# A change to a kernel

A Trainium2 kernel in Tile for eight cores. Each change is traced through the code before it is run; then its result is given, and at the end why.

## The inputs

From the reference program:

~~~python
kernel_name = 'mk_decoder_postln_d1_seqx_r8_1b9ce9'
~~~

The reference program's inputs, by name, type and shape, before any split over the cores:

~~~text
x: bfloat16 [32, 64, 512]
ctx_4096: bfloat16 [32, 64, 512]
mask_BxSxS2_ff1: bfloat16 [32, 64, 64]
L0_attn_Wq: bfloat16 [512, 512]
L0_attn_bq: bfloat16 [512]
L0_attn_Wk: bfloat16 [512, 512]
L0_attn_bk: bfloat16 [512]
L0_attn_Wv: bfloat16 [512, 512]
L0_attn_bv: bfloat16 [512]
L0_attn_Wo: bfloat16 [512, 512]
L0_attn_bo: bfloat16 [512]
L0_xattn_wq: bfloat16 [512, 4096]
L0_xattn_wk: bfloat16 [512, 1024]
L0_xattn_wv: bfloat16 [512, 1024]
L0_xattn_wo: bfloat16 [4096, 512]
L0_ffn_gate_w: bfloat16 [16, 512]
L0_ffn_bias: bfloat16 [16]
L0_ffn_Wg: bfloat16 [16, 256, 512]
L0_ffn_Wu: bfloat16 [16, 256, 512]
L0_ffn_Wd: bfloat16 [16, 512, 256]
L0_ffn_Sg: bfloat16 [256, 512]
L0_ffn_Su: bfloat16 [256, 512]
L0_ffn_Sd: bfloat16 [512, 256]
~~~

## The kernel

This version passes the check below. Lines that stand in the diff are not repeated here, as marked.

~~~python
import math
import numpy as np
import ml_dtypes
import concourse.bass as bass
import concourse.tile as tile
from concourse import mybir
BF = mybir.dt.bfloat16
F32 = mybir.dt.float32
AF = mybir.ActivationFunctionType
ALU = mybir.AluOpType
AX = mybir.AxisListType
ALL = [list(range(8))]
CORES = ("core_a", "core_b", "hbm")
NEG = -1e30
EPS = 1e-5
def input_shard_spec():
    s = (CORES, None, None)
    return {
        "x": s,
        "ctx_4096": s,
        "mask_BxSxS2_ff1": s,
        "L0_ffn_Wg": s,
        "L0_ffn_Wu": s,
        "L0_ffn_Wd": s,
    }
def _tables():
    bf = ml_dtypes.bfloat16
    ident = np.eye(128, dtype=np.float32)
    q = np.arange(128)[:, None] % 64
    k = np.arange(64)[None, :]
    causal = np.where(k <= q, 0.0, NEG).astype(np.float32)
    inv = 1.0 / 10000.0 ** (np.arange(0, 128, 2, dtype=np.float32) / 128)
    ang = inv[:, None].astype(np.float32) * np.arange(64, dtype=np.float32)[None, :]
    cos = np.concatenate([np.cos(ang)] * 2, 0)
    sin = np.concatenate([np.sin(ang)] * 2, 0)
    cb = np.concatenate([ident, causal, cos, sin], 1).astype(bf)
    par = (np.arange(128) // 16) % 2
    cf = np.concatenate([ident, (par == 0)[:, None], (par == 1)[:, None]], 1).astype(np.float32)
    return cb, cf
def bc(ap, dim, n):
    ap = ap.unsqueeze(dim)
    sh = list(ap.shape)
    sh[dim] = n
    return ap.broadcast_to(sh)
def kernel(tc, ins, outs):
    nc = tc.nc
    ins = {k: v[tuple(slice(None) for _ in v.shape)] for k, v in ins.items()}
    outs = [o[tuple(slice(None) for _ in o.shape)] for o in outs]
    V, S, P, G = nc.vector, nc.scalar, nc.tensor, nc.gpsimd
    cbn, cfn = _tables()
# ... lines 51 to 56 stand in the diff
        tc.sbuf_pool(name="act", bufs=1) as act,
# ... lines 58 to 71 stand in the diff
        cosT = cb[:, 192:256]
        sinT = cb[:, 256:320]
        nat = {}
# ... lines 75 to 84 stand in the diff
        nc.scalar.dma_start(out=bqk[0:4, :], in_=ins["L0_attn_bq"].rearrange("(o p) -> o p", p=128))
# ... lines 86 to 95 stand in the diff
        nc.sync.dma_start(out=wv[:], in_=ins["L0_xattn_wv"].rearrange("(c p) n -> p c n", p=128))
        mk = act.tile([128, 2, 64], BF, name="mk")
# ... lines 98 to 128 stand in the diff
                pt = ps("ptr", BF)
                v = pt[:, 0:ncol * n * 128].rearrange("p (c r) -> p c r", c=ncol)
# ... lines 131 to 153 stand in the diff
            mv = wkp.tile([128, 2], F32, tag="mv", name="mv")
            V.bn_aggr(mv[:], st[:])
            ve = wkp.tile([128, 1], F32, tag="ve", name="ve")
            V.tensor_scalar(ve[:], mv[:, 1:2], EPS, None, ALU.add)
# ... lines 158 to 263 stand in the diff
            S.copy(ra[:], Aps.rearrange("p (n h k) -> p n h k", n=n, h=2))
            S.copy(rb[:], Bps.rearrange("p (n h k) -> p n h k", n=n, h=2))
            t1 = wkp.tile([128, 8, 64], BF, tag="t1", name="t1", bufs=1)
            t2 = wkp.tile([128, 8, 64], BF, tag="t2", name="t2", bufs=1)
            t3 = wkp.tile([128, 8, 64], BF, tag="t3", name="t3", bufs=1)
            t4 = wkp.tile([128, 8, 64], BF, tag="t4", name="t4", bufs=1)
            av = ra[:].rearrange("p n h k -> p (n h) k")
            bv = rb[:].rearrange("p n h k -> p (n h) k")
# ... lines 272 to 440 stand in the diff
            V.tensor_scalar(sg[:], th[:], 0.5, 0.5, ALU.mult, ALU.add)
            V.tensor_tensor(sg[:], sg[:], ebf[:], ALU.add)
            m8 = wkp.tile([128, 8], F32, tag="m8", name="m8")
            V.max(m8[:], sg[:])
            s4 = wkp.tile([128, 1], F32, tag="s4", name="s4")
            V.reduce_sum(s4[:], m8[:, 0:4], axis=AX.X)
            V.tensor_scalar(s4[:], s4[:], 1e-20, None, ALU.add)
            r4 = wkp.tile([128, 1], F32, tag="r4", name="r4")
            V.reciprocal(r4[:], s4[:])
# ... lines 450 to 472 stand in the diff
                    o = mat * 256 + i * 128
                    for c in range(4):
                        P.matmul(gu[:, o:o + 128], ww[:, c, i * 128:(i + 1) * 128], x2T[:, t, c, :],
                                 start=(c == 0), stop=(c == 3))
# ... lines 477 to 496 stand in the diff
            yb = wkp.tile([128, 512], BF, tag="xb", name="yb")
            V.tensor_scalar(yb[:], xp[:], mv[:, 0:1], rs[:], ALU.subtract, ALU.mult)
            every = big.tile([128, 8, 512], BF, offset=(96 + 8 * t) * KB, name=f"every{t}")
            with tc.collective(replica_groups=ALL, shared_outs=[every[:]], sems=1) as cc:
# ... lines 501 to 503 stand in the diff
~~~

## The check

Each version is built for the chip and then run in the instruction-level simulator with its race detector on. The run must end, and the outputs must be finite and agree with the reference within bounds. A version can fail by a data race, a semaphore race, a deadlock, NaN or inf, wrong values, a read of memory that it has not written, or a refusal by the build. The simulator fills memory that was never written with NaN and refuses most reads of bytes that still belong to an earlier tile. Tile gives a tile its slot at its first write; tiles of one tag take their slots in the order in which the code first writes them, while other ready work may be reordered; a deadlock over slots is found when the kernel is built. The race detector takes semaphore waits and drains, with what follows from them, as order. Queue order serves between TensorE's matmuls and transposes, except in the row-tile case below; on another engine it does not order a compute instruction's write after an earlier compute instruction's read, whatever the distance. It also counts as data races, when nothing orders them, two engines on one PSUM bank and 32-partition quadrant, reads included; two matmuls from different row tiles of one tiling mode into one bank and quadrant; and two Pool instructions in which different Q7 cores both read or both write the same 16 partitions, the cores being counted from each operand's start partition. A wait on an engine's compute instruction covers its earlier compute instructions. Most reads of SBUF or PSUM bytes last written under another tensor's name are refused, padding included.

## Change 1, to the kernel above

~~~diff
--- before.py
+++ after.py
@@ -51,6 +51,7 @@
     cb_d = nc.inline_tensor(cbn, "const_bf")
     cf_d = nc.inline_tensor(cfn, "const_f32")
     KB = 1024
+    ET = mybir.EngineType
     with (
         tc.sbuf_pool(name="big", bufs=1) as big,
         tc.sbuf_pool(name="cst", bufs=1) as cst,
@@ -58,14 +59,15 @@
         tc.sbuf_pool(name="wk", bufs=2) as wkp,
         tc.psum_pool(name="ps", bufs=6) as psp,
         tc.psum_pool(name="acc", bufs=2) as accp,
+        tc.manual_schedule(engines={ET.PE, ET.DVE, ET.Activation, ET.Pool, ET.SP}),
     ):
         def ps(name="b", dt=F32):
             return psp.tile([128, 512] if dt == F32 else [128, 1024], dt, tag="ps", name=name)
+        xf = ins["x"].flatten_outer_dims()
+        cxf = ins["ctx_4096"].flatten_outer_dims()
         cb = cst.tile([128, 320], BF, name="cb")
         nc.sync.dma_start(out=cb[:], in_=cb_d[:, :])
         xn = big.tile([128, 2, 512], BF, offset=80 * KB, name="xn")
-        xf = ins["x"].flatten_outer_dims()
-        cxf = ins["ctx_4096"].flatten_outer_dims()
         nc.scalar.dma_start(out=xn[:], in_=xf.rearrange("(t p) d -> p t d", p=128))
         ident = cb[:, 0:128]
         causal = cb[:, 128:192]
@@ -75,10 +77,11 @@
         wT = {}
         for i, nm in enumerate(("q", "k", "v", "o")):
             wT[nm] = big.tile([128, 4, 512], BF, offset=i * 4 * KB, name="wT_" + nm)
-        for i, nm in enumerate(("q", "k", "v", "o")):
-            nt = big.tile([128, 4, 512], BF, offset=(16 + 4 * (i % 2)) * KB, name="nat_" + nm)
-            nc.sync.dma_start(out=nt[:], in_=ins["L0_attn_W" + nm].rearrange("(o p) d -> p o d", p=128))
-            nat[nm] = nt
+            nat[nm] = big.tile([128, 4, 512], BF, offset=(16, 20, 40, 44)[i] * KB, name="nat_" + nm)
+        def load_nat(nm):
+            nc.sync.dma_start(out=nat[nm][:], in_=ins["L0_attn_W" + nm].rearrange("(o p) d -> p o d", p=128))
+        load_nat("q")
+        load_nat("k")
         cf = cst.tile([128, 130], F32, name="cf")
         nc.scalar.dma_start(out=cf[:], in_=cf_d[:, :])
         bqk = cst.tile([8, 128], BF, name="bqk")
@@ -86,10 +89,12 @@
         nc.scalar.dma_start(out=bqk[4:8, :], in_=ins["L0_attn_bk"].rearrange("(o p) -> o p", p=128))
         bvb = cst.tile([128, 512], BF, name="bvb")
         nc.scalar.dma_start(out=bvb[:], in_=ins["L0_attn_bv"].partition_broadcast(128))
-        bob = cst.tile([128, 512], BF, name="bob")
+        bob = cst.tile([128, 512], BF, tag="bob", name="bob")
         nc.scalar.dma_start(out=bob[:], in_=ins["L0_attn_bo"].partition_broadcast(128))
+        load_nat("v")
+        load_nat("o")
         cx = big.tile([128, 2, 512], BF, offset=82 * KB, name="cx")
-        nc.scalar.dma_start(out=cx[:], in_=cxf.rearrange("(t p) d -> p t d", p=128))
+        nc.sync.dma_start(out=cx[:], in_=cxf.rearrange("(t p) d -> p t d", p=128))
         wk = big.tile([128, 4, 1024], BF, offset=24 * KB, name="wk")
         nc.sync.dma_start(out=wk[:], in_=ins["L0_xattn_wk"].rearrange("(c p) n -> p c n", p=128))
         wv = big.tile([128, 4, 1024], BF, offset=32 * KB, name="wv")
@@ -98,31 +103,32 @@
         nc.scalar.dma_start(
             out=mk[:], in_=ins["mask_BxSxS2_ff1"].flatten_outer_dims().rearrange("(t p) k -> p t k", p=128)
         )
-        gw = cst.tile([16, 512], BF, name="gw")
-        nc.scalar.dma_start(out=gw[:], in_=ins["L0_ffn_gate_w"][:, :])
         ebb = cst.tile([128, 16], BF, name="ebb")
         nc.scalar.dma_start(out=ebb[:], in_=ins["L0_ffn_bias"].partition_broadcast(128))
         wq = []
+        wqd = ins["L0_xattn_wq"].rearrange("(c p) n -> p c n", p=128)
         for g, off in enumerate((48, 56, 64, 72)):
-            w = big.tile([128, 4, 1024], BF, offset=off * KB, name=f"wq{g}")
-            wq.append(w)
-        wqd = ins["L0_xattn_wq"].rearrange("(c p) n -> p c n", p=128)
+            wq.append(big.tile([128, 4, 1024], BF, offset=off * KB, name=f"wq{g}"))
         def load_wq(g):
             nc.sync.dma_start(out=wq[g][:], in_=wqd[:, :, g * 1024:(g + 1) * 1024])
-        load_wq(0)
-        load_wq(1)
-        wo = big.tile([128, 32, 512], BF, offset=96 * KB, name="wo")
+        wod = ins["L0_xattn_wo"].rearrange("(h p) d -> p h d", p=128)
+        wos = [big.tile([128, 16, 512], BF, offset=96 * KB, name="wo0"), None]
+        def load_wo(i):
+            if i:
+                wos[1] = big.tile([128, 16, 512], BF, offset=112 * KB, name="wo1")
+            nc.sync.dma_start(out=wos[i][:], in_=wod[:, i * 16:(i + 1) * 16, :])
         myT = big.tile([128, 2, 3, 1024], BF, offset=134 * KB, name="myT")
         moe = [None, None]
         shw = big.tile([128, 3, 1024], BF, offset=128 * KB, name="shw")
+        def cpv(out, in_):
+            V.tensor_copy(out, in_)
+        def cps(out, in_):
+            S.copy(out, in_)
         evn = [0]
-        def evac(out, in_):
+        def alt(out, in_):
             evn[0] += 1
-            if evn[0] % 2:
-                V.tensor_copy(out, in_)
-            else:
-                S.copy(out, in_)
-        def transT(dst, src, nrow, ncol):
+            (cpv if evn[0] % 2 else cps)(out, in_)
+        def transT(dst, src, nrow, ncol, ev):
             per = 1024 // (ncol * 128)
             for r0 in range(0, nrow, per):
                 n = min(per, nrow - r0)
@@ -131,23 +137,15 @@
                 for c in range(ncol):
                     for r in range(n):
                         P.transpose(v[:, c, r * 128:(r + 1) * 128], src[:, r0 + r, c * 128:(c + 1) * 128], ident)
-                evac(dst[:, :, r0 * 128:(r0 + n) * 128], v)
+                ev(dst[:, :, r0 * 128:(r0 + n) * 128], v)
         xT = big.tile([128, 4, 256], BF, offset=84 * KB, name="xT")
-        transT(xT, xn, 2, 4)
-        pb = ps("pb", BF)
-        P.transpose(pb[:, 0:8], bqk[:, :], cb[0:8, 0:8])
+        xres = act.tile([128, 2, 512], F32, name="xres")
+        x1 = xres
+        x2 = xres
+        x1T = act.tile([128, 2, 4, 128], BF, name="x1T")
+        x2T = x1T
+        mh = cst.tile([128, 1], F32, name="mh")
         bcol = cst.tile([128, 8], F32, name="bcol")
-        V.tensor_copy(bcol[:], pb[:, 0:8])
-        for nm in ("q", "k", "v"):
-            transT(wT[nm], nat[nm], 4, 4)
-        xres = act.tile([128, 2, 512], F32, name="xres")
-        for t in range(2):
-            G.tensor_tensor(xres[:, t, :], xn[:, t, :], bob[:], ALU.add)
-        mh = cst.tile([128, 1], F32, name="mh")
-        G.memset(mh[:], -0.5)
-        x1 = xres
-        x1T = act.tile([128, 2, 4, 128], BF, name="x1T")
-        x2 = xres
         def ln_stats(src):
             st = wkp.tile([128, 6], F32, tag="st", name="st")
             V.bn_stats(st[:], src)
@@ -158,106 +156,124 @@
             rs = wkp.tile([128, 1], F32, tag="rs", name="rs")
             G.tensor_tensor(rs[:], ve[:], mh[:], ALU.pow)
             return mv, rs
-        def self_attn(t):
-            tok = slice(t * 128, (t + 1) * 128)
-            qps, kps, vps = ps("qps"), ps("kps"), ps("vps")
+        SA = [dict(), dict()]
+        so = lambda t, off: int((112 + 7.5 * t + off) * KB)
+        def s_q(t):
+            d = SA[t]
+            qps = ps("qps")
             for o in range(4):
                 for c in range(4):
-                    P.matmul(qps[:, o * 128:(o + 1) * 128], wT["q"][:, c, o * 128:(o + 1) * 128], xT[:, c, tok],
-                             start=(c == 0), stop=(c == 3))
-            qT = big.tile([128, 4, 128], BF, offset=int((96 + 12 * t + 0) * KB), name=f"qT{t}")
-            V.tensor_tensor(qT[:], qps[:].rearrange("p (o k) -> p o k", o=4),
-                            bc(bcol[:, 0:4], 2, 128), ALU.add)
+                    P.matmul(qps[:, o * 128:(o + 1) * 128], wT["q"][:, c, o * 128:(o + 1) * 128],
+                             xT[:, c, t * 128:(t + 1) * 128], start=(c == 0), stop=(c == 3))
+            d["qT"] = qT = big.tile([128, 4, 128], BF, offset=so(t, 0), name=f"qT{t}")
+            V.tensor_tensor(qT[:], qps[:].rearrange("p (o k) -> p o k", o=4), bc(bcol[:, 0:4], 2, 128), ALU.add)
+        def s_k(t):
+            d = SA[t]
+            kps = ps("kps")
             for o in range(4):
                 for c in range(4):
-                    P.matmul(kps[:, o * 128:(o + 1) * 128], wT["k"][:, c, o * 128:(o + 1) * 128], xT[:, c, tok],
-                             start=(c == 0), stop=(c == 3))
-            kT = big.tile([128, 4, 2, 64], BF, offset=int((96 + 12 * t + 1) * KB), name=f"kT{t}")
+                    P.matmul(kps[:, o * 128:(o + 1) * 128], wT["k"][:, c, o * 128:(o + 1) * 128],
+                             xT[:, c, t * 128:(t + 1) * 128], start=(c == 0), stop=(c == 3))
+            kT = big.tile([128, 4, 2, 64], BF, offset=so(t, 1), name=f"kT{t}")
             V.tensor_tensor(kT[:], kps[:].rearrange("p (o h k) -> p o h k", o=4, h=2),
                             bc(bc(bcol[:, 4:8], 2, 2), 3, 64), ALU.add)
-            kEO = big.tile([128, 4, 2, 2, 64], BF, offset=int((96 + 12 * t + 2) * KB), name=f"kEO{t}")
+            d["kEO"] = kEO = big.tile([128, 4, 2, 2, 64], BF, offset=so(t, 2), name=f"kEO{t}")
             for pr in range(2):
                 V.tensor_scalar(kEO[:, :, :, pr, :], kT[:], cf[:, 128 + pr:129 + pr], None, ALU.mult)
-            for c in range(4):
-                P.matmul(vps[:], xT[:, c, tok], wT["v"][:, c, :], start=(c == 0), stop=(c == 3))
-            Va = big.tile([128, 32, 17], BF, offset=int((96 + 12 * t + 4) * KB), name=f"Va{t}")
-            Vs = big.tile([128, 32, 17], BF, offset=int((96 + 12 * t + 5.5) * KB), name=f"Vs{t}")
+        def s_v(t):
+            d = SA[t]
+            vps = ps("vps")
+            for c in range(4):
+                P.matmul(vps[:], xT[:, c, t * 128:(t + 1) * 128], wT["v"][:, c, :], start=(c == 0), stop=(c == 3))
+            Va = d["Va"] = big.tile([128, 32, 17], BF, offset=so(t, 4), name=f"Va{t}")
+            Vs = d["Vs"] = big.tile([128, 32, 17], BF, offset=so(t, 5.25), name=f"Vs{t}")
             G.memset(Va[:, :, 16:17], 1.0)
             G.memset(Vs[:, :, 16:17], 1.0)
             V.tensor_tensor(Va[:, :, 0:16], vps[:].rearrange("p (h d) -> p h d", d=16),
                             bvb[:].rearrange("p (h d) -> p h d", d=16), ALU.add)
             S.copy(Vs[0:64, :, 0:16], Va[64:128, :, 0:16])
             S.copy(Vs[64:128, :, 0:16], Va[0:64, :, 0:16])
-            sc = []
-            for m in range(4):
-                s = ps("sc")
-                P.matmul(s[:].rearrange("p (h k) -> p h k", k=64), ident,
-                         bc(causal, 1, 8), start=True, stop=False, skip_group_check=True)
-                sc.append(s)
+        def s_sc(t, mm):
+            d = SA[t]
+            if mm == 0:
+                d["Pm"] = big.tile([128, 4, 8, 64], BF, offset=(40 + 4 * t) * KB, name=f"Pm{t}")
+                d["mx"] = wkp.tile([128, 4, 8], F32, tag="mx", name="mx")
+            qT, kEO, Pm, mx = d["qT"], d["kEO"], d["Pm"], d["mx"]
+            sc = {}
+            for m in (2 * mm, 2 * mm + 1):
+                sc[m] = ps("sc")
+                P.matmul(sc[m][:].rearrange("p (h k) -> p h k", k=64), ident, bc(causal, 1, 8),
+                         start=True, stop=False, skip_group_check=True)
             for c in range(4):
                 for hb in range(2):
-                    for m in range(4):
+                    for m in sc:
                         P.matmul(sc[m][hb * 64:(hb + 1) * 64, c * 128:(c + 1) * 128],
                                  qT[32 * m:32 * m + 32, c, hb * 64:(hb + 1) * 64],
                                  kEO[32 * m:32 * m + 32, c, hb, :, :].rearrange("p a k -> p (a k)"),
                                  start=False, stop=True, skip_group_check=True)
-            Pm = big.tile([128, 4, 8, 64], BF, offset=(40 + 4 * t) * KB, name=f"Pm{t}")
-            mx = wkp.tile([128, 4, 8], F32, tag="mx", name="mx")
-            for m in range(4):
+            for m in sc:
                 v = sc[m][:].rearrange("p (h k) -> p h k", k=64)
                 V.reduce_max(mx[:, m, :], v, axis=AX.X)
                 V.tensor_tensor(Pm[:, m], v, bc(mx[:, m, :], 2, 64), ALU.subtract)
                 S.activation(Pm[:, m], Pm[:, m], AF.Exp, scale=0.25)
-            PT = big.tile([128, 4, 4, 128], BF, offset=(88 + 4 * t) * KB, name=f"PT{t}")
-            for mm in range(2):
-                pt = ps("pt", BF)
-                for i in range(8):
-                    m, c = mm * 2 + i // 4, i % 4
-                    P.transpose(pt[:, i * 128:(i + 1) * 128],
-                                Pm[:, m, 2 * c:2 * c + 2, :].rearrange("p a k -> p (a k)"), ident)
-                evac(PT[:, 2 * mm:2 * mm + 2], pt[:].rearrange("p (m c k) -> p m c k", m=2, c=4))
-            att = big.tile([128, 512], BF, offset=int((96 + 12 * t + 7) * KB), name=f"att{t}")
-            ov = [ps("o0"), ps("o1")]
-            for m in range(4):
+        def s_tr(t, mm, ev):
+            d = SA[t]
+            if mm == 0:
+                d["PT"] = big.tile([128, 4, 4, 128], BF, offset=(88 + 4 * t) * KB, name=f"PT{t}")
+            Pm, PT = d["Pm"], d["PT"]
+            pt = ps("pt", BF)
+            for i in range(8):
+                m, c = mm * 2 + i // 4, i % 4
+                P.transpose(pt[:, i * 128:(i + 1) * 128],
+                            Pm[:, m, 2 * c:2 * c + 2, :].rearrange("p a k -> p (a k)"), ident)
+            ev(PT[:, 2 * mm:2 * mm + 2], pt[:].rearrange("p (m c k) -> p m c k", m=2, c=4))
+        def s_pv(t, mm):
+            d = SA[t]
+            if mm == 0:
+                d["ov"] = [ps("o0"), ps("o1")]
+            ov, PT = d["ov"], d["PT"]
+            for m in (2 * mm, 2 * mm + 1):
                 for c in range(4):
                     for hb in range(2):
                         for pr in range(2):
-                            vx = Va if pr == hb else Vs
+                            vx = d["Va"] if pr == hb else d["Vs"]
                             i = m * 4 + c
                             P.matmul(ov[pr][hb * 64:(hb + 1) * 64, i * 17:(i + 1) * 17],
                                      PT[pr * 64:(pr + 1) * 64, m, c, hb * 64:(hb + 1) * 64],
                                      vx[pr * 64:(pr + 1) * 64, c * 8 + m * 2 + pr, :],
                                      start=True, stop=True)
+            if mm == 0:
+                return
+            att = d["att"] = big.tile([128, 512], BF, offset=so(t, 0), name=f"att{t}")
             for pr in range(2):
                 o = ov[pr][:, 0:272].rearrange("p (m c d) -> p m c d", m=4, c=4)
                 rs = wkp.tile([128, 4, 4], F32, tag="rsm", name="rsm")
                 V.reciprocal(rs[:], o[:, :, :, 16])
                 V.tensor_tensor(att[:].rearrange("p (c m a d) -> p a m c d", c=4, m=4, a=2)[:, pr],
                                 o[:, :, :, 0:16], bc(rs[:], 3, 16), ALU.mult)
-            aT = big.tile([128, 4, 128], BF, offset=int((96 + 12 * t + 8) * KB), name=f"aT{t}")
+        def s_at(t):
+            d = SA[t]
+            aT = d["aT"] = big.tile([128, 4, 128], BF, offset=so(t, 1), name=f"aT{t}")
             pt = ps("pat", BF)
             for c in range(4):
-                P.transpose(pt[:, c * 128:(c + 1) * 128], att[:, c * 128:(c + 1) * 128], ident)
+                P.transpose(pt[:, c * 128:(c + 1) * 128], d["att"][:, c * 128:(c + 1) * 128], ident)
             S.copy(aT[:], pt[:, 0:512].rearrange("p (c k) -> p c k", c=4))
+        def s_wo(t):
+            d = SA[t]
             op = ps("op")
             for c in range(4):
-                P.matmul(op[:], aT[:, c, :], wT["o"][:, c, :], start=(c == 0), stop=(c == 3))
+                P.matmul(op[:], d["aT"][:, c, :], wT["o"][:, c, :], start=(c == 0), stop=(c == 3))
             xp = wkp.tile([128, 512], F32, tag="xp", name="xp")
             V.tensor_tensor(xp[:], op[:], xres[:, t, :], ALU.add)
             mv, rs = ln_stats(xp[:])
-            xb = wkp.tile([128, 512], BF, tag="xb", name="xb")
+            d["xb"] = xb = wkp.tile([128, 512], BF, tag="xb", name="xb")
             V.tensor_scalar(xb[:], xp[:], mv[:, 0:1], rs[:], ALU.subtract, ALU.mult)
-            G.tensor_scalar(x1[:, t, :], xp[:], mv[:, 0:1], rs[:], ALU.subtract, ALU.mult)
+            V.tensor_scalar(x1[:, t, :], xp[:], mv[:, 0:1], rs[:], ALU.subtract, ALU.mult)
+        def s_x1(t):
             pt = ps("pxt", BF)
             for c in range(4):
-                P.transpose(pt[:, c * 128:(c + 1) * 128], xb[:, c * 128:(c + 1) * 128], ident)
+                P.transpose(pt[:, c * 128:(c + 1) * 128], SA[t]["xb"][:, c * 128:(c + 1) * 128], ident)
             S.copy(x1T[:, t], pt[:, 0:512].rearrange("p (c k) -> p c k", c=4))
-        transT(wT["o"], nat["o"], 4, 4)
-        self_attn(0)
-        self_attn(1)
-        load_wq(2)
-        load_wq(3)
-        nc.sync.dma_start(out=wo[:], in_=ins["L0_xattn_wo"].rearrange("(h p) d -> p h d", p=128))
         def rope(Aps, Bps, n, dA, dB):
             ra = wkp.tile([128, 4, 2, 64], BF, tag="ra", name="ra")
             rb = wkp.tile([128, 4, 2, 64], BF, tag="rb", name="rb")
@@ -272,169 +288,172 @@
             cv = bc(cosT, 1, 8)
             sv = bc(sinT, 1, 8)
             V.tensor_tensor(t1[:], av, cv, ALU.mult)
+            V.tensor_tensor(t4[:], av, sv, ALU.mult)
             V.tensor_tensor(t2[:], bv, sv, ALU.mult)
+            V.tensor_tensor(t3[:], bv, cv, ALU.mult)
             V.tensor_tensor(dA, t1[:].rearrange("p a k -> p (a k)"), t2[:].rearrange("p a k -> p (a k)"), ALU.subtract)
-            V.tensor_tensor(t3[:], bv, cv, ALU.mult)
-            V.tensor_tensor(t4[:], av, sv, ALU.mult)
             V.tensor_tensor(dB, t3[:].rearrange("p a k -> p (a k)"), t4[:].rearrange("p a k -> p (a k)"), ALU.add)
         cT = big.tile([128, 4, 256], BF, offset=86 * KB, name="cT")
-        transT(cT, cx, 2, 4)
         kA = act.tile([128, 2, 4, 128], BF, name="kA")
         kB = act.tile([128, 2, 4, 128], BF, name="kB")
         VAs = [big.tile([128, 1024], BF, offset=(146 + 4 * t) * KB, name=f"VA{t}") for t in range(2)]
         VSs = [big.tile([128, 1024], BF, offset=(148 + 4 * t) * KB, name=f"VS{t}") for t in range(2)]
         mb = act.tile([128, 2, 64], BF, name="mb")
-        V.tensor_scalar(mb[:], mk[:], 0.0, NEG, ALU.is_equal, ALU.mult)
-        def cross_kv(t):
+        def c_k(t):
             tok = slice(t * 128, (t + 1) * 128)
             A, B = ps("ka"), ps("kb")
-            for g in range(4):
-                for half, dst in ((0, A), (1, B)):
+            for half, dst in ((0, A), (1, B)):
+                for g in range(4):
                     for c in range(4):
                         for i in range(2):
                             o = g * 256 + i * 128 + half * 64
                             P.matmul(dst[i * 64:(i + 1) * 64, g * 128:(g + 1) * 128], wk[:, c, o:o + 64],
                                      cT[:, c, tok], start=(c == 0), stop=(c == 3))
             rope(A[:], B[:], 4, kA[:, t].rearrange("p g k -> p (g k)"), kB[:, t].rearrange("p g k -> p (g k)"))
-            for nh in range(2):
-                vp = ps("vp")
-                for c in range(4):
-                    P.matmul(vp[:], cT[:, c, tok], wv[:, c, nh * 512:(nh + 1) * 512], start=(c == 0), stop=(c == 3))
-                S.copy(VAs[t][:, nh * 512:(nh + 1) * 512], vp[:])
-                S.copy(VSs[t][0:64, nh * 512:(nh + 1) * 512], vp[64:128, :])
-                V.tensor_copy(VSs[t][64:128, nh * 512:(nh + 1) * 512], vp[0:64, :])
-        cross_kv(0)
-        cross_kv(1)
+        def c_v(t, nh):
+            tok = slice(t * 128, (t + 1) * 128)
+            vp = ps("vp")
+            for c in range(4):
+                P.matmul(vp[:], cT[:, c, tok], wv[:, c, nh * 512:(nh + 1) * 512], start=(c == 0), stop=(c == 3))
+            S.copy(VAs[t][:, nh * 512:(nh + 1) * 512], vp[:])
+            S.copy(VSs[t][0:64, nh * 512:(nh + 1) * 512], vp[64:128, :])
+            S.copy(VSs[t][64:128, nh * 512:(nh + 1) * 512], vp[0:64, :])
         mn = [0]
         def mnat(shape):
             mn[0] += 1
             return big.tile(shape, BF, offset=(16 + 2 * (mn[0] % 4)) * KB, name=f"mnat{mn[0]}")
-        def trans_moe(j):
-            for i, nm in enumerate(("Wg", "Wu")):
-                nt = mnat([128, 2, 512])
-                nc.sync.dma_start(out=nt[:], in_=ins["L0_ffn_" + nm][j].rearrange("(r p) d -> p r d", p=128))
-                transT(myT[:, j, i].rearrange("p (c r) -> p c r", c=4), nt, 2, 4)
-            nt = mnat([128, 4, 256])
-            nc.sync.dma_start(out=nt[:], in_=ins["L0_ffn_Wd"][j].rearrange("(r p) d -> p r d", p=128))
-            transT(myT[:, j, 2].rearrange("p (c r) -> p c r", c=2), nt, 4, 2)
+        pend = []
+        def load_moe(srcs):
+            for dst, src, fl in srcs:
+                nt = mnat([128, 2, 512] if fl == 4 else [128, 4, 256])
+                nc.sync.dma_start(out=nt[:], in_=src.rearrange("(r p) d -> p r d", p=128))
+                pend.append((dst, nt, fl))
+        def trans_pend(n, ev):
+            for _ in range(n):
+                dst, nt, fl = pend.pop(0)
+                transT(dst.rearrange("p (c r) -> p c r", c=fl), nt, 2 if fl == 4 else 4, fl, ev)
         def bcast(j):
             moe[j] = big.tile([128, 8, 3, 1024], BF, offset=48 * j * KB, name=f"moe{j}")
             with tc.collective(replica_groups=ALL, shared_outs=[moe[j][:]], sems=1) as cc:
                 src = myT[:, j].rearrange("p a b -> p (a b)")
                 dst = moe[j][:].rearrange("p r a b -> p r (a b)")
-                inc = cc.remote_dma_broadcast_einops(dst, src, remote_sem=cc.sems[0], repeat="R p f -> S p R f")
+                cc.remote_dma_broadcast_einops(dst, src, remote_sem=cc.sems[0], repeat="R p f -> S p R f")
                 cc.wait_inc(cc.sems[0], 16, acquire=[moe[j][:]])
-        trans_moe(0)
-        trans_moe(1)
-        for i, nm in enumerate(("Sg", "Su")):
-            nt = mnat([128, 2, 512])
-            nc.sync.dma_start(out=nt[:], in_=ins["L0_ffn_" + nm].rearrange("(r p) d -> p r d", p=128))
-            transT(shw[:, i].rearrange("p (c r) -> p c r", c=4), nt, 2, 4)
-        nt = mnat([128, 4, 256])
-        nc.sync.dma_start(out=nt[:], in_=ins["L0_ffn_Sd"].rearrange("(r p) d -> p r d", p=128))
-        transT(shw[:, 2].rearrange("p (c r) -> p c r", c=2), nt, 4, 2)
-        bcast(0)
         gwT = cst.tile([128, 4, 16], F32, name="gwT")
-        pg = ps("pg", BF)
-        for c in range(4):
-            P.transpose(pg[:, c * 16:(c + 1) * 16], gw[:, c * 128:(c + 1) * 128], cb[0:16, 0:16])
-        V.tensor_copy(gwT[:], pg[:, 0:64].rearrange("p (c e) -> p c e", c=4))
         ebf = cst.tile([128, 16], F32, name="ebf")
-        V.tensor_copy(ebf[:], ebb[:])
-        x2T = x1T
         cwbs = [None, None]
-        def cross(t):
-            wop = accp.tile([128, 512], F32, tag="acc", name="wop")
-            for gp in range(2):
-                qA, qB = [], []
-                for g2 in range(2):
-                    g = gp * 2 + g2
-                    A, B = ps("qa"), ps("qb")
+        wops = [None, None]
+        U = {}
+        def x_q(t, gp):
+            d = U[t, gp] = dict(qA=[], qB=[])
+            for g2 in range(2):
+                g = gp * 2 + g2
+                A, B = ps("qa"), ps("qb")
+                for half, dst in ((0, A), (1, B)):
                     for j in range(4):
-                        for half, dst in ((0, A), (1, B)):
-                            for c in range(4):
-                                for i in range(2):
-                                    o = i * 512 + j * 128 + half * 64
-                                    P.matmul(dst[i * 64:(i + 1) * 64, j * 128:(j + 1) * 128],
-                                             wq[g][:, c, o:o + 64], x1T[:, t, c, :],
-                                             start=(c == 0), stop=(c == 3))
-                    a = wkp.tile([128, 4, 128], BF, tag=f"qA{g2}", name="qA", bufs=1)
-                    b = wkp.tile([128, 4, 128], BF, tag=f"qB{g2}", name="qB", bufs=1)
-                    rope(A[:], B[:], 4, a[:].rearrange("p g k -> p (g k)"), b[:].rearrange("p g k -> p (g k)"))
-                    qA.append(a)
-                    qB.append(b)
-                sc = []
+                        for c in range(4):
+                            for i in range(2):
+                                o = i * 512 + j * 128 + half * 64
+                                P.matmul(dst[i * 64:(i + 1) * 64, j * 128:(j + 1) * 128],
+                                         wq[g][:, c, o:o + 64], x1T[:, t, c, :], start=(c == 0), stop=(c == 3))
+                a = wkp.tile([128, 4, 128], BF, tag=f"qA{g2}", name="qA")
+                b = wkp.tile([128, 4, 128], BF, tag=f"qB{g2}", name="qB")
+                rope(A[:], B[:], 4, a[:].rearrange("p g k -> p (g k)"), b[:].rearrange("p g k -> p (g k)"))
+                d["qA"].append(a)
+                d["qB"].append(b)
+        def x_sc(t, gp):
+            d = U[t, gp]
+            sc = []
+            for rr in range(2):
+                s = ps("xsc")
+                P.matmul(s[:].rearrange("p (h k) -> p h k", k=64), ident, bc(mb[:, t], 1, 8),
+                         start=True, stop=False, skip_group_check=True)
+                sc.append(s)
+            for g2 in range(2):
+                g = gp * 2 + g2
+                for j in range(4):
+                    for half in range(2):
+                        qq, kk = (d["qA"], kA) if half == 0 else (d["qB"], kB)
+                        for hb in range(2):
+                            for rr in range(2):
+                                i = g2 * 4 + j
+                                P.matmul(sc[rr][hb * 64:(hb + 1) * 64, i * 64:(i + 1) * 64],
+                                         qq[g2][rr * 64:(rr + 1) * 64, j, hb * 64:(hb + 1) * 64],
+                                         kk[rr * 64:(rr + 1) * 64, t, g, hb * 64:(hb + 1) * 64],
+                                         start=False, stop=(half == 1), skip_group_check=True)
+            d["Pm"] = Pm = wkp.tile([128, 2, 8, 64], BF, tag="xPm", name="xPm")
+            mx = wkp.tile([128, 2, 8], F32, tag="xmx", name="xmx")
+            sm = wkp.tile([128, 2, 8], F32, tag="xsm", name="xsm")
+            rc = wkp.tile([128, 2, 8], F32, tag="xrc", name="xrc")
+            for rr in range(2):
+                v = sc[rr][:].rearrange("p (h k) -> p h k", k=64)
+                V.reduce_max(mx[:, rr, :], v, axis=AX.X)
+                V.tensor_tensor(Pm[:, rr], v, bc(mx[:, rr, :], 2, 64), ALU.subtract)
+                S.activation(Pm[:, rr], Pm[:, rr], AF.Exp, scale=1.0 / math.sqrt(128.0))
+            for rr in range(2):
+                V.reduce_sum(sm[:, rr, :], Pm[:, rr], axis=AX.X)
+                V.reciprocal(rc[:, rr, :], sm[:, rr, :])
+                G.tensor_tensor(Pm[:, rr], Pm[:, rr], bc(rc[:, rr, :], 2, 64), ALU.mult)
+        def x_tr(t, gp):
+            d = U[t, gp]
+            d["PT"] = PT = wkp.tile([128, 2, 4, 128], BF, tag="xPT", name="xPT")
+            pt = ps("xpt", BF)
+            for rr in range(2):
+                for i in range(4):
+                    P.transpose(pt[:, (rr * 4 + i) * 128:(rr * 4 + i + 1) * 128],
+                                d["Pm"][:, rr, 2 * i:2 * i + 2, :].rearrange("p a k -> p (a k)"), ident)
+            for rr in range(2):
+                (cpv if rr else cps)(PT[:, rr], pt[:, rr * 512:(rr + 1) * 512].rearrange("p (i k) -> p i k", i=4))
+        def x_pv(t, gp):
+            d = U[t, gp]
+            PT = d["PT"]
+            d["oT"] = []
+            for g2 in range(2):
+                g = gp * 2 + g2
+                oT = wkp.tile([128, 2, 2, 2, 128], BF, tag="oT", name="oT")
+                ov = [ps("xo0"), ps("xo1")]
                 for rr in range(2):
-                    s = ps("xsc")
-                    P.matmul(s[:].rearrange("p (h k) -> p h k", k=64), ident, bc(mb[:, t], 1, 8),
-                             start=True, stop=False, skip_group_check=True)
-                    sc.append(s)
-                for g2 in range(2):
-                    g = gp * 2 + g2
-                    for j in range(4):
-                        for half in range(2):
-                            qq, kk = (qA, kA) if half == 0 else (qB, kB)
-                            for hb in range(2):
-                                for rr in range(2):
-                                    i = g2 * 4 + j
-                                    P.matmul(sc[rr][hb * 64:(hb + 1) * 64, i * 64:(i + 1) * 64],
-                                             qq[g2][rr * 64:(rr + 1) * 64, j, hb * 64:(hb + 1) * 64],
-                                             kk[rr * 64:(rr + 1) * 64, t, g, hb * 64:(hb + 1) * 64],
-                                             start=False, stop=(half == 1), skip_group_check=True)
-                Pm = wkp.tile([128, 2, 8, 64], BF, tag="xPm", name="xPm")
-                mx = wkp.tile([128, 2, 8], F32, tag="xmx", name="xmx")
-                sm = wkp.tile([128, 2, 8], F32, tag="xsm", name="xsm")
-                rc = wkp.tile([128, 2, 8], F32, tag="xrc", name="xrc")
+                    kv = 2 * g + rr
+                    for hb in range(2):
+                        for jp in range(2):
+                            vx = VAs[t] if jp == hb else VSs[t]
+                            o = ov[jp][:].rearrange("p (r j h k) -> p r j h k", r=2, j=2, h=2)
+                            P.matmul(o[:, rr, :, hb, :],
+                                     vx[jp * 64:(jp + 1) * 64, kv * 128:(kv + 1) * 128],
+                                     PT[jp * 64:(jp + 1) * 64, rr, g2 * 2:g2 * 2 + 2, hb * 64:(hb + 1) * 64],
+                                     start=True, stop=True)
+                for jp in range(2):
+                    (cpv if jp else cps)(oT[:, :, :, jp, :], ov[jp][:].rearrange("p (r j k) -> p r j k", r=2, j=2))
+                d["oT"].append(oT)
+        def x_wo(t, gp):
+            d = U[t, gp]
+            if gp == 0:
+                wops[t] = accp.tile([128, 512], F32, tag="acc", name="wop")
+            for g2 in range(2):
+                g = gp * 2 + g2
                 for rr in range(2):
-                    v = sc[rr][:].rearrange("p (h k) -> p h k", k=64)
-                    V.reduce_max(mx[:, rr, :], v, axis=AX.X)
-                    V.tensor_tensor(Pm[:, rr], v, bc(mx[:, rr, :], 2, 64), ALU.subtract)
-                    S.activation(Pm[:, rr], Pm[:, rr], AF.Exp, scale=1.0 / math.sqrt(128.0))
-                    V.reduce_sum(sm[:, rr, :], Pm[:, rr], axis=AX.X)
-                    V.reciprocal(rc[:, rr, :], sm[:, rr, :])
-                    G.tensor_tensor(Pm[:, rr], Pm[:, rr], bc(rc[:, rr, :], 2, 64), ALU.mult)
-                PT = wkp.tile([128, 2, 4, 128], BF, tag="xPT", name="xPT")
-                pt = ps("xpt", BF)
-                for rr in range(2):
-                    for i in range(4):
-                        P.transpose(pt[:, (rr * 4 + i) * 128:(rr * 4 + i + 1) * 128],
-                                    Pm[:, rr, 2 * i:2 * i + 2, :].rearrange("p a k -> p (a k)"), ident)
-                evac(PT[:], pt[:].rearrange("p (r i k) -> p r i k", r=2, i=4))
-                for g2 in range(2):
-                    g = gp * 2 + g2
-                    oT = wkp.tile([128, 2, 2, 2, 128], BF, tag="oT", name="oT")
-                    ov = [ps("xo0"), ps("xo1")]
-                    for rr in range(2):
-                        kv = 2 * g + rr
-                        for hb in range(2):
-                            for jp in range(2):
-                                vx = VAs[t] if jp == hb else VSs[t]
-                                o = ov[jp][:].rearrange("p (r j h k) -> p r j h k", r=2, j=2, h=2)
-                                P.matmul(o[:, rr, :, hb, :],
-                                         vx[jp * 64:(jp + 1) * 64, kv * 128:(kv + 1) * 128],
-                                         PT[jp * 64:(jp + 1) * 64, rr, g2 * 2:g2 * 2 + 2, hb * 64:(hb + 1) * 64],
-                                         start=True, stop=True)
-                    for jp in range(2):
-                        evac(oT[:, :, :, jp, :], ov[jp][:].rearrange("p (r j k) -> p r j k", r=2, j=2))
-                    for rr in range(2):
-                        for jj in range(2):
-                            for jp in range(2):
-                                h = (2 * g + rr) * 4 + jj * 2 + jp
-                                P.matmul(wop[:], oT[:, rr, jj, jp, :], wo[:, h, :],
-                                         start=(h == 0), stop=(h == 31))
+                    for jj in range(2):
+                        for jp in range(2):
+                            h = (2 * g + rr) * 4 + jj * 2 + jp
+                            P.matmul(wops[t][:], d["oT"][g2][:, rr, jj, jp, :], wos[h // 16][:, h % 16, :],
+                                     start=(h == 0), stop=(h == 31))
+        R = [dict(), dict()]
+        def x_ln(t):
             xp = wkp.tile([128, 512], F32, tag="xp", name="xp2")
-            V.tensor_tensor(xp[:], wop[:], x1[:, t, :], ALU.add)
+            V.tensor_tensor(xp[:], wops[t][:], x1[:, t, :], ALU.add)
             mv, rs = ln_stats(xp[:])
             V.tensor_scalar(x2[:, t, :], xp[:], mv[:, 0:1], rs[:], ALU.subtract, ALU.mult)
+        def x_t2(t):
             pt = ps("p2t")
             for c in range(4):
                 P.transpose(pt[:, c * 128:(c + 1) * 128], x2[:, t, c * 128:(c + 1) * 128], cf[:, 0:128])
-            x2f = wkp.tile([128, 4, 128], F32, tag="x2f", name="x2f", bufs=1)
+            x2f = R[t]["x2f"] = wkp.tile([128, 4, 128], F32, tag="xp", name="x2f")
+            S.copy(x2f[:], pt[:].rearrange("p (c k) -> p c k", c=4))
             V.tensor_copy(x2T[:, t], pt[:].rearrange("p (c k) -> p c k", c=4))
-            S.copy(x2f[:], pt[:].rearrange("p (c k) -> p c k", c=4))
+        def r_gate(t):
             lp = ps("lp")
             for c in range(4):
-                P.matmul(lp[:, 0:16], x2f[:, c, :], gwT[:, c, :], start=(c == 0), stop=(c == 3))
+                P.matmul(lp[:, 0:16], R[t]["x2f"][:, c, :], gwT[:, c, :], start=(c == 0), stop=(c == 3))
             th = wkp.tile([128, 16], F32, tag="th", name="th")
             S.activation(th[:], lp[:, 0:16], AF.Tanh, scale=0.5)
             sg = wkp.tile([128, 16], F32, tag="sgm", name="sgm")
@@ -450,23 +469,22 @@
             cw = wkp.tile([128, 16], F32, tag="cw", name="cw")
             V.tensor_scalar(cw[:], sg[:], m8[:, 3:4], None, ALU.is_ge)
             V.tensor_tensor(cw[:], cw[:], sg[:], ALU.mult)
-            cwh = wkp.tile([128, 16], BF, tag="cwh", name="cwh")
+            cwh = R[t]["cwh"] = wkp.tile([128, 16], BF, tag="cwh", name="cwh")
             V.tensor_scalar(cwh[:], cw[:], r4[:], None, ALU.mult)
+        def r_cwb(t):
             cwb = cwbs[t] = big.tile([128, 16, 128], BF, offset=(146 + 4 * t) * KB, name=f"cwb{t}")
             for q in range(4):
                 cp = ps("cwp")
                 for e in range(4):
                     ee = q * 4 + e
-                    P.matmul(cp[:, e * 128:(e + 1) * 128], cwh[:, ee:ee + 1].broadcast_to([128, 128]), ident,
+                    P.matmul(cp[:, e * 128:(e + 1) * 128], R[t]["cwh"][:, ee:ee + 1].broadcast_to([128, 128]), ident,
                              start=True, stop=True)
-                S.copy(cwb[:, q * 4:(q + 1) * 4, :], cp[:].rearrange("p (e k) -> p e k", e=4))
-        cross(0)
-        cross(1)
-        bcast(1)
-        def expert(t, acc, w, e, first, last):
+                alt(cwb[:, q * 4:(q + 1) * 4, :], cp[:].rearrange("p (e k) -> p e k", e=4))
+        accs = [None, None]
+        Z = []
+        def e_gu(t, w, e, first=False, last=False):
             wg = w[:, 0].rearrange("p (c r) -> p c r", c=4)
             wu = w[:, 1].rearrange("p (c r) -> p c r", c=4)
-            wd = w[:, 2].rearrange("p (c r) -> p c r", c=2)
             gu = ps("gu")
             for mat, ww in ((0, wg), (1, wu)):
                 for i in range(2):
@@ -477,20 +495,19 @@
             sg = wkp.tile([128, 2, 128], BF, tag="sg", name="sg", bufs=3)
             S.activation(sg[:], gu[:, 0:256].rearrange("p (i k) -> p i k", i=2), AF.Silu)
             if e is not None:
-                G.tensor_tensor(sg[:], sg[:], bc(cwbs[t][:, e, :], 1, 2), ALU.mult)
+                V.tensor_tensor(sg[:], sg[:], bc(cwbs[t][:, e, :], 1, 2), ALU.mult)
             z = wkp.tile([128, 2, 128], BF, tag="z", name="z", bufs=3)
             V.tensor_tensor(z[:], gu[:, 256:512].rearrange("p (i k) -> p i k", i=2), sg[:], ALU.mult)
+            Z.append((t, w, z, first, last))
+        def e_dn():
+            t, w, z, first, last = Z.pop(0)
+            wd = w[:, 2].rearrange("p (c r) -> p c r", c=2)
+            if first:
+                accs[t] = accp.tile([128, 512], F32, tag="acc", name=f"macc{t}")
             for i in range(2):
-                P.matmul(acc[:], z[:, i, :], wd[:, i, :], start=(first and i == 0), stop=(last and i == 1))
-        accs = [accp.tile([128, 512], F32, tag="acc", name=f"macc{t}") for t in range(2)]
-        for t in range(2):
-            expert(t, accs[t], shw, None, True, False)
-        for j in range(2):
-            for t in range(2):
-                for r in range(8):
-                    expert(t, accs[t], moe[j][:, r], 2 * r + j, False, j == 1 and r == 7)
+                P.matmul(accs[t][:], z[:, i, :], wd[:, i, :], start=(first and i == 0), stop=(last and i == 1))
         of = outs[0].flatten_outer_dims().rearrange("(r t p) d -> t p r d", r=8, t=2)
-        for t in range(2):
+        def final(t):
             xp = wkp.tile([128, 512], F32, tag="xp", name="xp3")
             V.tensor_tensor(xp[:], accs[t][:], x2[:, t, :], ALU.add)
             mv, rs = ln_stats(xp[:])
@@ -501,3 +518,113 @@
                 cc.remote_dma_broadcast_einops(every[:], yb[:], remote_sem=cc.sems[0], repeat="R p f -> S p R f")
                 cc.wait_inc(cc.sems[0], 16, acquire=[every[:]])
             nc.sync.dma_start(out=of[t], in_=every[:])
+        G.memset(mh[:], -0.5)
+        transT(xT, xn, 2, 4, cpv)
+        pb = ps("pb", BF)
+        P.transpose(pb[:, 0:8], bqk[:, :], cb[0:8, 0:8])
+        V.tensor_copy(bcol[:], pb[:, 0:8])
+        for t in range(2):
+            G.tensor_tensor(xres[:, t, :], xn[:, t, :], bob[:], ALU.add)
+        transT(wT["q"], nat["q"], 4, 4, alt)
+        transT(wT["k"], nat["k"], 4, 4, alt)
+        s_q(0)
+        transT(wT["v"], nat["v"], 4, 4, cps)
+        s_k(0)
+        s_q(1)
+        s_sc(0, 0)
+        s_v(0)
+        s_sc(0, 1)
+        s_k(1)
+        gw = cst.tile([16, 512], BF, tag="bob", name="gw")
+        nc.sync.dma_start(out=gw[:], in_=ins["L0_ffn_gate_w"][:, :])
+        load_wq(0)
+        load_moe([(myT[:, 0, 0], ins["L0_ffn_Wg"][0], 4), (myT[:, 0, 1], ins["L0_ffn_Wu"][0], 4),
+                  (myT[:, 0, 2], ins["L0_ffn_Wd"][0], 2)])
+        load_wq(1)
+        transT(wT["o"], nat["o"], 4, 4, cps)
+        transT(cT, cx, 2, 4, cps)
+        s_sc(1, 0)
+        s_v(1)
+        s_tr(0, 0, cps)
+        c_v(0, 0)
+        s_tr(0, 1, cps)
+        s_pv(0, 0)
+        s_pv(0, 1)
+        s_sc(1, 1)
+        c_v(0, 1)
+        s_at(0)
+        trans_pend(2, cps)
+        load_moe([(myT[:, 1, 0], ins["L0_ffn_Wg"][1], 4), (myT[:, 1, 1], ins["L0_ffn_Wu"][1], 4)])
+        s_wo(0)
+        s_tr(1, 0, cps)
+        trans_pend(1, cps)
+        load_moe([(myT[:, 1, 2], ins["L0_ffn_Wd"][1], 2), (shw[:, 0], ins["L0_ffn_Sg"], 4)])
+        s_tr(1, 1, cps)
+        s_pv(1, 0)
+        s_pv(1, 1)
+        V.tensor_scalar(mb[:], mk[:], 0.0, NEG, ALU.is_equal, ALU.mult)
+        c_k(0)
+        s_x1(0)
+        s_at(1)
+        c_v(1, 0)
+        s_wo(1)
+        load_wo(0)
+        load_wq(2)
+        load_moe([(shw[:, 1], ins["L0_ffn_Su"], 4), (shw[:, 2], ins["L0_ffn_Sd"], 2)])
+        load_wq(3)
+        load_wo(1)
+        c_v(1, 1)
+        c_k(1)
+        s_x1(1)
+        x_q(0, 0)
+        trans_pend(5, cps)
+        bcast(0)
+        pg = ps("pg", BF)
+        for c in range(4):
+            P.transpose(pg[:, c * 16:(c + 1) * 16], gw[:, c * 128:(c + 1) * 128], cb[0:16, 0:16])
+        S.copy(gwT[:], pg[:, 0:64].rearrange("p (c e) -> p c e", c=4))
+        S.copy(ebf[:], ebb[:])
+        x_q(0, 1)
+        x_sc(0, 0)
+        x_q(1, 0)
+        x_tr(0, 0)
+        x_sc(0, 1)
+        x_pv(0, 0)
+        x_wo(0, 0)
+        x_q(1, 1)
+        bcast(1)
+        x_tr(0, 1)
+        x_sc(1, 0)
+        x_pv(0, 1)
+        x_wo(0, 1)
+        x_ln(0)
+        x_tr(1, 0)
+        x_sc(1, 1)
+        x_pv(1, 0)
+        x_t2(0)
+        x_wo(1, 0)
+        r_gate(0)
+        e_gu(0, shw, None, first=True)
+        x_tr(1, 1)
+        x_pv(1, 1)
+        r_cwb(0)
+        x_wo(1, 1)
+        x_ln(1)
+        seq = [(j, r) for j in range(2) for r in range(8)]
+        for n, (j, r) in enumerate(seq):
+            e_gu(0, moe[j][:, r], 2 * r + j, last=(n == 15))
+            e_dn()
+            if n == 2:
+                x_t2(1)
+            if n == 4:
+                r_gate(1)
+            if n == 6:
+                r_cwb(1)
+        e_gu(1, shw, None, first=True)
+        e_dn()
+        final(0)
+        for n, (j, r) in enumerate(seq):
+            e_gu(1, moe[j][:, r], 2 * r + j, last=(n == 15))
+            e_dn()
+        e_dn()
+        final(1)
~~~

### Trace

1. Hunks in order.
 - Header: `tc.manual_schedule(engines={...})` over five engines, and `ET`.
 - Loads: `nat` v and o move to 40 and 44 KB, `bob` gets a tag that `gw` later shares, and `cx` moves to the sync queue.
 - `wo` splits into `wos` at 96 and 112 KB. `cpv`, `cps`, `alt` and an `ev` argument replace `evac`.
 - Self attention is cut into `s_q` to `s_x1`. Its small tiles move to `so(t, off)`, 112 to 127 KB, with `att` and `aT` reusing offsets 0 and 1.
 - `rope` is reordered, and cross K/V becomes `c_k`, `c_v`.
 - `trans_moe` and the shared-expert loads become `load_moe`, `trans_pend` and the list `pend`.
 - `cross` becomes `x_q`, `x_sc`, `x_tr`, `x_pv`, `x_wo`, `x_ln`, `x_t2`, `r_gate`, `r_cwb`. `x2f` joins tag `xp`.
 - `expert` becomes `e_gu`, `e_dn` with list `Z`.
 - A long call list gives the new order.

2. `big` offsets at the front. `Pm0` (40 to 44 KB) covers `nat["v"]`. `transT(wT["v"], ...)` stands before `s_sc(0, 0)`, the first writer of `Pm0`. `Pm1` (44 to 48) covers `nat["o"]`; `transT(wT["o"], ...)` stands before `s_sc(1, 0)`. Both reuses come after the last read.

3. `so` for t=0: qT 112, kT 113, kEO 114 to 116, Va 116 plus 1088 bytes, Vs 117.25 plus 1088 bytes. This ends at 118.31, below 119.5 where t=1 starts; t=1 ends below 127. `att` replaces qT in `s_pv(t, 1)`, after `s_sc(t, 1)` for both t. `aT` replaces kT, read only in `s_k`. `wo1` (112 to 128) is first written by `load_wo(1)`, after `s_wo(1)` read `aT1`. No conflict.

4. Does the shared tag `bob` stall anything? `cst` has one slot per tag. `gw` is written after both `G.tensor_tensor(xres...)`, the only readers of `bob`. The sync queue waits only on Pool work whose inputs are loaded already, so it does not close a cycle.

5. PSUM tag `ps`, six slots. `s_pv` holds two `ov` tiles across two adjacent calls; `x_q` takes A and B and releases them in `rope`; `x_sc` holds two. No held tile waits on a writer behind six live ones. Tag `acc`, two slots: wop0, wop1, macc0, macc1. `x_ln(0)` reads wop0 before the first `e_dn`, and `x_ln(1)` reads wop1 long before macc1. The slots turn over.

6. Tag `xp`, two slots: xp, xp, xp2(0), x2f(0), xp2(1), x2f(1), xp3, xp3. x2f(0) is last read in `r_gate(0)`, while the next tile on its slot is x2f(1), at n == 2 of the loop. `qA0` with two slots: `x_q(1, 0)` needs the slot of (0,0), read by `x_sc(0, 0)` just before; `x_q(1, 1)` follows `x_sc(0, 1)`. `oT`: each pair is consumed by `x_wo` before the next `x_pv`.

7. `mnat` offsets are 16 + 2·(mn % 4): mn 1 to 9 give 18, 20, 22, 16, 18, 20, 22, 16, 18 KB. mn 5 and 6 reuse tiles 1 and 2 after `trans_pend(2, cps)`; mn 7 reuses 3 after `trans_pend(1, cps)`. mn 8 and 9 reuse tiles 4 and 5, whose transposes stand later, in the last `trans_pend`. Is that a deadlock? The sync queue stops at mn 8 until PE has transposed tile 4. Before that PE runs `c_v(1, 1)`, `c_k(1)`, `s_x1(1)` and `x_q(0, 0)`, which read wq0, wq1, wk and wv, all loaded ahead of mn 8. wq3 and wo1 behind it are needed only later. With order kept per engine, PE reaches tile 4 and the queue moves on. Only a single order across all engines would refuse this, and the list of engines does not say that.

8. Does every entry of `pend` get transposed? Appends:
 - first `load_moe`: Wg0, Wu0, Wd0 (3)
 - second: Wg1, Wu1 (5)
 - third: Wd1, Sg (7)
 - fourth: Su, Sd (9)

 Pops, `pend.pop(0)`:
 - `trans_pend(2, cps)`: Wg0, Wu0
 - `trans_pend(1, cps)`: Wd0
 - `trans_pend(5, cps)`: Wg1, Wu1, Wd1, Sg, Su

 That is 8 of 9. No other call to `trans_pend` stands in the call list. The entry `(shw[:, 2], ins["L0_ffn_Sd"], 2)` is loaded into mnat9 and never transposed.

9. Is `shw[:, 2]` written elsewhere? The old lines `transT(shw[:, 2]..., nt, 4, 2)` are removed. `shw` is at 128 KB, so part 2 lies at 132 to 134 KB. The other `big` tiles stop at 128 (`wo1`) or start at 134 (`myT`). Nothing writes those bytes under any name.

10. Who reads them? `e_gu(0, shw, None, first=True)` appends `(t, shw, z, ...)` to `Z`. In the loop at n = 0, `e_dn()` pops it, sets `wd = w[:, 2]` and issues `P.matmul(accs[t][:], z[:, i, :], wd[:, i, :], start=...)`. Its moving operand is 512 columns for i = 0 and 512 for i = 1, all unwritten. Every core does it, on every schedule.

11. Remaining places. `Z` lags by one: after the t=0 loop, `e_gu(1, shw...)` and `e_dn()` pop n = 15 with `last`, then `final(0)` reads macc0. The t=1 loop ends the same way. `bcast(0)` over 0 to 48 KB follows `c_k(1)` and the transposes; `bcast(1)` over 48 to 96 follows `x_q(1, 1)`, the last reader of wq. `cwb0` follows `x_pv(0, 1)`, `cwb1` follows `x_pv(1, 1)`. `x2T = x1T` for t=0 is rewritten after `x_q(0, 1)`. In `x_tr` ScalarE and VectorE read one bank; the Trainium skill's PSUM page counts that as a collision unless ordered, and Tile orders same-bank accesses of two engines.

12. Weighing. The certain fault is the missing ninth transpose: `e_dn` reads `shw[:, 2]`, never written. The mnat8 wait is a possible build-time stop but resolves per engine. The expected failure is a read of unwritten memory at the first down projection of the shared expert, with NaN as its other face.

Verdict before the run: it reads memory that it has not written, or goes out of bounds (chance of passing: 3 in 100).

### Result

The version read memory that it had not written, or went out of bounds.

~~~text
concourse.bass_interp.WorkerFailure: Worker process crashed during simulation: 1 (exit code 1), 2 (exit code 1), 3 (exit code 1), 4 (exit code 1), 5 (exit code 1), 6 (exit code 1), 7 (exit code 1), 8 (exit code 1)
Worker 1 raised RuntimeError: Attempt to read data for sbuf tensor shw_155 (id: 31) accessed memory that's uninitialized
(The other workers' errors are in this exception's `raised`, and on stderr.)
~~~

## Trying a fix

Steps 8 to 10 already found it: the message's uninitialized `shw_155` is `shw`, whose part 2 `e_dn` reads as `wd`. `trans_pend(5, cps)` leaves the `Sd` entry in `pend`; the ninth transpose must run before `bcast(0)` takes the bytes of its source tile.

~~~diff
--- before.py
+++ after.py
@@ -578,5 +578,5 @@
         s_x1(1)
         x_q(0, 0)
-        trans_pend(5, cps)
+        trans_pend(6, cps)
         bcast(0)
         pg = ps("pg", BF)
~~~

Counts 2, 1 and 6 now empty the nine entries, so all three parts of `shw` are written before use. The load of mnat9 waits only for tile 5, which PE transposes earlier in the same call, so no cycle forms. One more `ptr` tile turns over the `ps` slots at once. The first run stopped before the end, so a race or a fault in `final` may still show; the orders traced make that unlikely. Chance of passing: 88 in 100.

The patched version passed the check.

The run confirms that draining the ninth entry before `bcast(0)` suffices, and that no race or deadlock was hidden behind the fault; the patched version was not run on a chip. The patch cures the fault, gives up no part of the change, and the code shows no other place to mend. The forecast's "waits only for tile 5" is too narrow: the mnat9 load also stands behind mnat8 on the sync queue, which waits for tile 4.

## Why change 1 failed

The deciding rule, from the check's description, is that memory never written may as a rule not be read. Before the change each load of routed or shared expert weights stood directly beside its own `transT`, so no count could leave one out.

The output on a chip would be wrong as well (not run, inferred from the code): the shared expert's down matmul would take whatever bytes SBUF held there before.

The trace in hindsight. Steps 8, 9 and 10 decided it, and they hold. Step 7 rested partly on a guess about the builder, "Only a single order across all engines would refuse this". The runs settle that doubt: the failing version was built without a deadlock over slots and ran in the simulator until the refused read, and the patched version passed with loads 8 and 9 still waiting on transposes that stand later in the code. The "NaN as its other face" of step 12 did not show in the printed message, which refuses the read itself.

To carry over. When direct load-and-transpose code becomes a first-in, first-out list drained by literal counts, add up appends and pops over the whole call list. Then name the entry left over and find the reader of its destination.
